# A change to a kernel

A Trainium2 kernel in raw Bass. Each change is traced through the code before it is run; then its result is given, and at the end why.

## The inputs

From the reference program:

~~~python
kernel_name = 'mk_audio_tower_d1_tok_audfeat512_r4_0e0c5d'
~~~

The reference program's inputs, by name, type and shape:

~~~text
x: float32 [128, 1024, 8]
L0_tok_W: float32 [128, 128]
L0_tok_b: float32 [128]
L0_tok_ln_g: float32 [128]
L0_tok_ln_b: float32 [128]
L0_tok_pos_emb: float32 [1, 511, 128]
L0_tok_type_emb: float32 [4, 128]
L0_attn_B_real: float32 [128, 128]
L0_attn_B_img: float32 [128, 128]
L0_attn_nu: float32 [128]
L0_attn_theta: float32 [128]
L0_attn_delta: float32 [128]
L0_attn_h0_real: float32 [128]
L0_attn_h0_img: float32 [128]
L0_ffn_gate_w: float32 [64, 128]
L0_ffn_w1: float32 [64, 128, 64]
L0_ffn_w3: float32 [64, 128, 64]
L0_ffn_w2: float32 [64, 64, 128]
L0_ffn_sw1: float32 [128, 128]
L0_ffn_sw3: float32 [128, 128]
L0_ffn_sw2: float32 [128, 128]
~~~

## The kernel

This version passes the check below. Parts that the changes do not touch are left out, as marked.

~~~python
from contextlib import ExitStack
import concourse.bass as bass
from concourse import mybir
F32 = mybir.dt.float32
F16 = mybir.dt.float16
BF16 = mybir.dt.bfloat16
U32 = mybir.dt.uint32
ALU = mybir.AluOpType
ACT = mybir.ActivationFunctionType
AX = mybir.AxisListType.X
B, D = 128, 128
STEPS = 511
NP = 512
C, PATCH, STRIDE = 8, 16, 8
SEG = STRIDE * C
FIRST = 128
GR, CH = 4, 16
NG = NP // GR
NC_A = FIRST // CH
NC = NP // CH
E, HID, CAP = 64, 64, 256
ROUTE_SCALE = 2.5
EPS = 1e-5
ROW = D + 4
ROWS = B * NP + CAP
FG = FIRST // GR + 1
HALF_PI = 1.5707963267948966
def wait(eng, sem, value):
    if isinstance(value, int) and value <= 0:
        return
    eng.wait_ge(sem, value)
def tower(nc, x, W, b, ln_g, ln_b, posA, pos, type_emb, Br, Bi, nu, theta, delta, h0r, h0i,
          gate_w, w13, w2, sw1, sw3, sw2, out):
    u_dram = nc.dram_tensor("u_dram", [128, FG, GR * 2 * 128], F32, kind="Internal").ap()
    h1_dram = nc.dram_tensor("h1_dram", [128, FG, GR * 128], F32, kind="Internal").ap()
    rT_dram = nc.dram_tensor("rT_dram", [NP - FIRST, 128], F32, kind="Internal").ap()
    x3_dram = nc.dram_tensor("x3_dram", [ROWS, ROW], F32, kind="Internal").ap()
    scratch = dict(u=u_dram, h1=h1_dram, rT=rT_dram, x3=x3_dram)
    with ExitStack() as ctx:
        def sb(name, shape, dt=F32):
            return ctx.enter_context(nc.sbuf_tensor(name, shape, dt))
# ... lines 42 to 50 left out
            top=sb("top", [128, 2, NP]),
            eps=sb("eps", [128, GR]), minus=sb("minus", [128, GR]),
            halfneg=sb("halfneg", [128, NP]),
            g2=sb("g2", [128, 2 * GR, 2, 128]),
        )
        setup(nc, keep, W, Br, Bi, nu, theta, delta, h0r, h0i)
        front(nc, keep, scratch, x, W, b, ln_g, ln_b, posA, type_emb)
        with ExitStack() as inner:
            A = inner.enter_context(nc.sbuf_tensor("A", [128, CH, 2, 128], F32))
            P = inner.enter_context(nc.sbuf_tensor("P", [128, NP - FIRST, 2], F32))
            keep["A"], keep["P"] = A, P
            between(nc, keep, scratch, pos)
            scan(nc, keep, scratch, pos, gate_w, sw1, sw3, sw2, out)
        routed(nc, keep, scratch, w13, w2, out)
def setup(nc, keep, W, Br, Bi, nu, theta, delta, h0r, h0i):
    ident, ones, turn, Bj = keep["ident"], keep["ones"], keep["turn"], keep["Bj"]
    colC, colS, decay, carry = keep["colC"], keep["colS"], keep["decay"], keep["carry"]
    with ExitStack() as ctx:
        def sb(name, shape, dt=F32):
            return ctx.enter_context(nc.sbuf_tensor(name, shape, dt))
        def sem(name):
            return keep["sems"].enter_context(nc.semaphore("c_" + name))
        cols = sb("cols", [128, 8])
# ... lines 74 to 79 left out
        ps = ctx.enter_context(nc.psum_tensor("s_ps", [128, 2, GR, 128], F32))
        psd = ctx.enter_context(nc.psum_tensor("s_psd", [128, 512], F32))
# ... lines 82 to 85 left out
        def _(sp):
            for i, v in enumerate((nu, theta, delta, h0r, h0i)):
                sp.dma_start(cols[:, i:i + 1], v.rearrange("(p a) -> p a", a=1)).then_inc(s_in, 16)
            sp.dma_start(Bw[:, 0, :], Br).then_inc(s_in, 16)
            sp.dma_start(Bw[:, 1, :], Bi).then_inc(s_in, 16)
            sp.wait_ge(s_in, 112)
        @block.gpsimd
        def _(pool):
            nc.gpsimd.memset(ident[:], 0.0).then_inc(s_id, 1)
            nc.gpsimd.memset(ones[:], 1.0).then_inc(s_id, 1)
            nc.gpsimd.memset(zeros[:], 0.0).then_inc(s_id, 1)
            nc.gpsimd.memset(keep["halfneg"][:], -0.5).then_inc(s_id, 1)
            nc.gpsimd.memset(keep["eps"][:], EPS)
            nc.gpsimd.memset(keep["minus"][:], -1.0)
            nc.gpsimd.memset(cols[:, 5:6], HALF_PI).then_inc(s_id, 1)
            pool.wait_ge(s_id, 5)
            nc.gpsimd.affine_select(out=ident[:], in_=ident[:], compare_op=ALU.not_equal, fill=1.0, base=0,
                                    pattern=[[-1, 128]], channel_multiplier=1).then_inc(s_id, 1)
        @block.scalar
        def _(act):
            act.wait_ge(s_in, 112)
            act.wait_ge(s_id, 5)
            nc.scalar.activation(cols[:, 6:7], cols[:, 0:1], ACT.Exp).then_inc(s_act, 1)
            act.wait_ge(s_act, 1)
            nc.scalar.activation(decay[:], cols[:, 6:7], ACT.Exp, scale=-1.0).then_inc(s_act, 1)
            nc.scalar.activation(colC[:, 1:2], cols[:, 1:2], ACT.Sin, bias=cols[:, 5:6]).then_inc(s_act, 1)
            nc.scalar.activation(colS[:, 1:2], cols[:, 1:2], ACT.Sin).then_inc(s_act, 1)
        @block.vector
        def _(dve):
            done = [0]
            def then(ins):
                done[0] += 1
                ins.then_inc(s_dve, 1)
                dve.wait_ge(s_dve, done[0])
# ... lines 120 to 167 left out
        def _(pe):
            pe.wait_ge(s_id, 6)
            pe.wait_ge(s_diag, 1)
            nc.tensor.matmul(psd[:, 0:128], ones[:], diag_delta[:], start=True, stop=True).then_inc(s_pd, 1)
            pe.wait_ge(s_diag, 2 * CH)
            for q in range(CH // GR):
                wait(pe, s_bcu, q)
                for p in range(2):
                    ins = nc.tensor.matmul(ps[:, p, :, :], ones[:], turn[:, q * GR:(q + 1) * GR, p, :],
                                           start=True, stop=True)
                ins.then_inc(s_bc, 1)
def front(nc, keep, scratch, x, W, b, ln_g, ln_b, posA, type_emb):
    ident, Bj, halfneg, base = keep["ident"], keep["Bj"], keep["halfneg"], keep["base"]
    L_H, L_STAT, L_V, L_U, L_OUT = 0, 1, 2, 3, 4
    used = []
    LAST = FG + L_OUT
    with ExitStack() as ctx:
        def sb(name, shape, dt=F32):
            return ctx.enter_context(nc.sbuf_tensor(name, shape, dt))
        def ps(name, shape):
            return ctx.enter_context(nc.psum_tensor(name, shape, F32))
        def sem(name):
            used.append(nc.alloc_semaphore(name="f_" + name))
            return used[-1]
        XW = (GR + 1) * SEG
# ... lines 193 to 223 left out
        HALF, BESSEL = range(2)
        KC = (0.5, 128.0 / 127.0)
# ... lines 226 to 238 left out
        def slots(eng, slot):
            for s in range(8):
                slot(s, s % 4)
            with eng.Fori(2, FIRST // CH) as c:
                for q in range(4):
                    slot(4 * c + q, q)
            for s in range(FIRST // GR, LAST):
                slot(s, s % 4)
        def live(s, lag):
            return not isinstance(s, int) or 0 <= s - lag < FG
        @block.sync
        def _(sp):
            sp.dma_start(Wp[:], W).then_inc(consts, 16)
            sp.dma_start(brow[:], b.rearrange("(a n) -> a n", a=1)).then_inc(consts, 16)
            sp.dma_start(lng[:], ln_g.partition_broadcast(128)).then_inc(consts, 16)
            sp.dma_start(lnb[:], ln_b.partition_broadcast(128)).then_inc(consts, 16)
            sp.wait_ge(pool_c, 2)
            for r in range(4):
                for i in range(GR):
                    sp.dma_start(rows[4 * i:4 * i + 4, r, i * 128:(i + 1) * 128], type_emb).then_inc(consts, 16)
            def slot(s, q):
                if live(s, L_V):
                    g = s - L_V
                    wait(sp, h1_ok, g + 1)
                    sp.dma_start(scratch["h1"][:, bass.ds(g, 1), :].rearrange("p a n -> p (a n)"),
                                 h1[:, (q - L_V) % 4, :, :].rearrange("p a n -> p (a n)")).then_inc(h1_out[(q - L_V) % 4], 16)
                if live(s, L_OUT):
                    g = s - L_OUT
                    wait(sp, u_sb, 2 * (g + 1))
                    sp.dma_start(scratch["u"][:, bass.ds(g, 1), :].rearrange("p a n -> p (a n)"),
                                 us[:, (q - L_OUT) % 2, :, :, :].rearrange("p a c n -> p (a c n)")).then_inc(u_out[(q - L_OUT) % 2], 16)
            slots(sp, slot)
            for i in range(4):
                sp.wait_ge(h1_out[i], 16 * ((FG - i + 3) // 4))
            for i in range(2):
                sp.wait_ge(u_out[i], 16 * ((FG - i + 1) // 2))
        @block.gpsimd
        def _(pool):
            nc.gpsimd.memset(rows[:], 0.0).then_inc(pool_c, 1)
            nc.gpsimd.memset(mask[:], 1.0).then_inc(pool_c, 1)
            for i, value in enumerate(KC):
                nc.gpsimd.memset(kc[:, i, :], value).then_inc(pool_c, 1)
            pool.wait_ge(pool_c, 2 + len(KC))
            pool.wait_ge(consts, 64 + 256)
            def inverse_std(mv, t, r, q2, stat, n, s1, s2, s3, s4):
                wait(pool, stat, 4 * n)
                nc.gpsimd.tensor_tensor(t[:, q2, 0, :], mv[:, q2, :, 1], keep["eps"][:], ALU.add).then_inc(s1, 1)
                nc.gpsimd.tensor_tensor(t[:, q2, 1, :], mv[:, q2, :, 0], keep["minus"][:], ALU.mult).then_inc(s2, 1)
                wait(pool, s1, n)
                nc.gpsimd.tensor_tensor(r[:, q2, 0, :], t[:, q2, 0, :], halfneg[:, 0:GR], ALU.pow).then_inc(s3, 1)
                wait(pool, s2, n)
                wait(pool, s3, n)
                nc.gpsimd.tensor_tensor(r[:, q2, 1, :], t[:, q2, 1, :], r[:, q2, 0, :], ALU.mult).then_inc(s4, 1)
            def slot(s, q):
                if live(s, L_V):
                    g, q2 = s - L_V, q % 2
                    wait(pool, xn_ok, 4 * (g - 1))
                    inverse_std(gmv, gt, gr, q2, gag, g + 1, gr1, gr2, gr3, gr4)
                if live(s, L_STAT):
                    g, q2 = s - L_STAT, (q - L_STAT) % 2
                    inverse_std(hmv, ht, hr, q2, hag, g + 1, hr1, hr2, hr3, hr4)
                    wait(pool, z_0, 4 * (g + 1))
                    wait(pool, z_2, g - 1)
                    nc.gpsimd.tensor_tensor(z1[:, q2, :, :], z0[:, q2, :, :],
                                            lng[:].unsqueeze(1).to_broadcast([128, GR, 128]), ALU.mult).then_inc(z_1, 1)
                    wait(pool, z_1, g + 1)
                    wait(pool, e_ok, g - 1)
                    nc.gpsimd.tensor_tensor(z2[:, q2, :, :], z1[:, q2, :, :],
                                            lnb[:].unsqueeze(1).to_broadcast([128, GR, 128]), ALU.add).then_inc(z_2, 1)
                if live(s, L_H):
                    q2 = q % 2
                    wait(pool, pag, 4 * (s + 1))
                    nc.gpsimd.tensor_tensor(tm[:, q2, 2, :], pmv[:, q2, :, 1], kc[:, BESSEL, :], ALU.mult).then_inc(std_ok, 1)
                    wait(pool, std_ok, 2 * s + 1)
                    wait(pool, tmk, 5 * (s - 1))
                    nc.gpsimd.tensor_tensor(tm[:, q2, 3, :], tm[:, q2, 2, :], kc[:, HALF, :], ALU.pow).then_inc(std_ok, 1)
            slots(pool, slot)
# ... lines 316 to 446 left out
        def _(pe):
            pe.wait_ge(consts, 64 + 256)
            def slot(s, q):
# ... lines 450 to 474 left out
                if live(s, L_V):
                    g, q2 = s - L_V, q % 2
                    pe.wait_ge(xn_ok, 4 * (g + 1))
                    wait(pe, xT_sb, g)
                    for i in range(GR):
                        ins = nc.tensor.transpose(p_xT[:, i * 128:(i + 1) * 128], xn[:, q2, i, :], ident[:])
                    ins.then_inc(xT_ps, 1)
                if live(s, L_U):
                    g, q2 = s - L_U, (q - L_U) % 2
                    wait(pe, xT_sb, g + 1)
                    wait(pe, u_sb, 2 * g)
                    for i in range(GR):
# ... lines 487 to 494 left out
def between(nc, keep, scratch, pos):
    ident, ones, Bj, base, A, P = (keep[k] for k in ("ident", "ones", "Bj", "base", "A", "P"))
    NB = NP - FIRST
    T = NB // 128
    with ExitStack() as ctx:
        def sb(name, shape, dt=F32):
            return ctx.enter_context(nc.sbuf_tensor(name, shape, dt))
        def ps(name, shape):
            return ctx.enter_context(nc.psum_tensor(name, shape, F32))
        def sem(name):
            return keep["sems"].enter_context(nc.semaphore("b_" + name))
# ... lines 506 to 513 left out
        R = sb("R", [128, T, 128])
        RT = sb("RT", [128, T, 128])
# ... lines 516 to 523 left out
        def _(sp):
            sp.dma_start(raw[:, 0:T, :], pos[FIRST:NP, :].rearrange("(t p) n -> p t n", p=128)).then_inc(pos_in, 16)
            sp.wait_ge(RT_ok, 1)
            sp.dma_start(scratch["rT"].rearrange("(t p) n -> p t n", p=128), RT[:]).then_inc(RT_out, 16)
            sp.wait_ge(RT_out, 16)
        @block.gpsimd
        def _(pool):
            nc.gpsimd.tensor_copy(raw[:, T, :], base[:]).then_inc(raw_ok, 1)
            pool.wait_ge(var_2, 1)
            nc.gpsimd.tensor_tensor(R[:].rearrange("p t n -> p (t n)"), var[:, 1, :], keep["halfneg"][:, 0:NB],
                                    ALU.pow).then_inc(R_ok, 1)
        @block.scalar
        def _(act):
            act.wait_ge(c_ps, 1)
            nc.scalar.activation(cT[:], p_c[:].rearrange("p (t n) -> p t n", n=128), ACT.Copy).then_inc(c_sb, 1)
            for q in range(4):
                act.wait_ge(A_ps, q + 1)
                nc.scalar.activation(A[:, 4 * q:4 * q + 4, :, :].rearrange("p a c n -> p (a c) n"), p_A[:, q % 2, :, :],
                                     ACT.Copy).then_inc(A_sb, 1)
            act.wait_ge(R_ps, 1)
            nc.scalar.activation(RT[:], p_c[:, 0:NB].rearrange("p (t n) -> p t n", n=128), ACT.Copy).then_inc(RT_ok, 1)
        @block.vector
        def _(dve):
            dve.wait_ge(pos_in, 16)
            dve.wait_ge(raw_ok, 1)
            for t in range(T + 1):
                nc.vector.bn_stats(bst[:, t, :], raw[:, t, :]).then_inc(st, 1)
            dve.wait_ge(st, T + 1)
            for t in range(T + 1):
                nc.vector.bn_aggr(bmv[:, t, :], bst[:, t, :]).then_inc(mv, 1)
            dve.wait_ge(mv, T + 1)
            for t in range(T + 1):
                nc.vector.tensor_scalar(cen[:, t, :], raw[:, t, :], bmv[:, t, 0:1], None, ALU.subtract).then_inc(cen_ok, 1)
            dve.wait_ge(c_sb, 1)
            nc.vector.tensor_scalar(twice[:], cT[:, T, :], 2.0, None, ALU.mult).then_inc(tw, 1)
            pT = cT[:, 0:T, :].rearrange("p t n -> p (t n)")
            nc.vector.tensor_tensor(sq[:], pT, pT, ALU.mult).then_inc(sq_ok, 1)
            dve.wait_ge(v_ps, 1)
            nc.vector.tensor_scalar(var[:, 0, :], p_v[:, 0:NB], 1.0 / D, bmv[:, T, 1:2], ALU.mult, ALU.add).then_inc(var_1, 1)
            dve.wait_ge(var_1, 1)
            nc.vector.tensor_scalar(var[:, 1, :], var[:, 0, :], 0.0, EPS, ALU.max, ALU.add).then_inc(var_2, 1)
            dve.wait_ge(P_ps, 1)
            view = P[:].rearrange("p (k j) c -> p j c k", j=CH)
            for h in range(2):
                nc.vector.tensor_copy(view[:, 8 * h:8 * h + 8, :, :],
                                      p_P[:, h, 0:8 * 2 * (NB // CH)].rearrange("p (j c k) -> p j c k", j=8, c=2)).then_inc(P_sb, 1)
        @block.tensor
        def _(pe):
            pe.wait_ge(cen_ok, T + 1)
            for t in range(T + 1):
                ins = nc.tensor.transpose(p_c[:, t * 128:(t + 1) * 128], cen[:, t, :], ident[:])
            ins.then_inc(c_ps, 1)
            pe.wait_ge(c_sb, 1)
            pe.wait_ge(tw, 1)
            pT = cT[:, 0:T, :].rearrange("p t n -> p (t n)")
            nc.tensor.matmul(p_v[:, 0:NB], twice[:], pT, start=True, stop=False)
            pe.wait_ge(sq_ok, 1)
            nc.tensor.matmul(p_v[:, 0:NB], ones[:], sq[:], start=False, stop=True).then_inc(v_ps, 1)
            for q in range(4):
                wait(pe, A_sb, q - 1)
                for i in range(4):
                    for c in range(2):
                        ins = nc.tensor.matmul(p_A[:, q % 2, 2 * i + c, :], Bj[:, 4 * q + i, c, :], cT[:, T, :],
                                               start=True, stop=True)
                ins.then_inc(A_ps, 1)
            K = NB // CH
            for j in range(CH):
                for c in range(2):
                    o = ((j % 8) * 2 + c) * K
                    ins = nc.tensor.matmul(p_P[:, j // 8, o:o + K], Bj[:, j, c, :],
                                           pT.rearrange("p (k j) -> p j k", j=CH)[:, j, :], start=True, stop=True)
            ins.then_inc(P_ps, 1)
            pe.wait_ge(R_ok, 1)
            for t in range(T):
                ins = nc.tensor.transpose(p_c[:, t * 128:(t + 1) * 128], R[:, t, :], ident[:])
            ins.then_inc(R_ps, 1)
def scan(nc, keep, scratch, pos, gate_w, sw1, sw3, sw2, out):
    ident, turn, decay, base, carry, g2, top, halfneg, A, P, colC, colS = (keep[k] for k in (
        "ident", "turn", "decay", "base", "carry", "g2", "top", "halfneg", "A", "P", "colC", "colS"))
    L_Y, L_H2, L_X3, L_FF, L_HS, L_OUT, L_ST = 1, 2, 3, 4, 5, 6, 7
    with ExitStack() as ctx:
        def sb(name, shape, dt=F32):
            return ctx.enter_context(nc.sbuf_tensor(name, shape, dt))
        def ps(name, shape):
            return ctx.enter_context(nc.psum_tensor(name, shape, F32))
        def sem(name):
            return keep["sems"].enter_context(nc.semaphore("m_" + name))
        gT = sb("gT", [128, E])
        w13 = sb("w13", [128, 2, 128])
        w2s = sb("w2s", [128, 128])
        gnat = sb("gnat", [E, 128])
        ub = sb("ub", [128, 4, GR, 2, 128])
        h1 = sb("h1b", [128, 4, GR, 128])
        posb = sb("posb", [128, 4, GR, 128])
        Rb = sb("Rb", [128, 4, GR, 128])
        ap_ = sb("ap_", [128, GR * 2, 128])
        tre = sb("tre", [128, 2, 128])
        h2 = sb("h2", [128, 4, GR, 128])
        st3 = sb("st3", [128, GR, 6])
        mv3 = sb("mv3", [128, 2, GR, 2])
        t3 = sb("t3", [128, 2, 2, GR])
        r3 = sb("r3", [128, 2, 2, GR])
        x3 = sb("x3", [128, 4, GR, ROW])
        xTs = sb("xTs", [128, 2, GR * 128])
        sa = sb("sa", [128, 2, GR * 128])
        hs = sb("hs", [128, 2, GR * 128])
        mx = sb("mx", [128, 4, GR, 8])
        ix = sb("ix", [128, 4, GR, 8], U32)
        ob = sb("ob", [128, 2, GR * 128])
        zr = sb("zr", [128, 2 * ROW])
        one8 = sb("one8", [128, GR, 2])
        p_y = ps("p_y", [128, 2, 512])
        p_xT, p_a, p_z, p_s = (ps(n, [128, 512]) for n in ("p_xT3", "p_a", "p_z", "p_s"))
        p_l = ps("p_l", [128, 2, 512])
        consts, prep, gt_ps, gt_sb, zeros_out = sem("consts"), sem("prep"), sem("gt_ps"), sem("gt_sb"), sem("zeros_out")
        u_in, h1_in, pos_in, R_in, x3_out = ([sem(f"{n}{i}") for i in range(4)] for n in ("u_in", "h1_in", "pos_in", "R_in", "x3_out"))
        o_out = [sem(f"o_out{i}") for i in range(2)]
        names = ("ap_ok u_pool h1_pool rec turned y_ps h2_ok bn ag r3a r3b r3c r3d x3_ok xT_ps xT_sb lg_ps a_ps z_ps "
                 "silu_ok hs_ok sh_ps out_ok mx_ok ix_ok aug").split()
        (ap_ok, u_pool, h1_pool, rec, turned, y_ps, h2_ok, bn, ag, r3a, r3b, r3c, r3d, x3_ok, xT_ps, xT_sb, lg_ps, a_ps,
         z_ps, silu_ok, hs_ok, sh_ps, out_ok, mx_ok, ix_ok, aug) = (sem(n) for n in names)
        block = ctx.enter_context(nc.Block())
        GA = FIRST // GR
        def slots(eng, slot, lag):
            for s in range(8):
                slot(s, s % 4, 0)
            with eng.Fori(2, NC_A) as c:
                for q in range(4):
                    slot(4 * c + q, q, 0)
            for s in range(GA, GA + 4):
                slot(s, s % 4, 1)
            with eng.Fori(NC_A + 1, NC) as c:
                for q in range(4):
                    slot(4 * c + q, q, 1)
            for s in range(NG, NG + lag):
                slot(s, s % 4, 1)
        def live(s, lag):
            return not isinstance(s, int) or 0 <= s - lag < NG
        @block.sync
        def _(sp):
            sp.dma_start(gnat[:], gate_w).then_inc(consts, 16)
            sp.dma_start(w13[:, 0, :], sw1).then_inc(consts, 16)
            sp.dma_start(w13[:, 1, :], sw3).then_inc(consts, 16)
            sp.dma_start(w2s[:], sw2).then_inc(consts, 16)
            sp.wait_ge(prep, 2)
            sp.dma_start(scratch["x3"][B * NP:ROWS, :].rearrange("(p a) n -> p (a n)", p=128), zr[:]).then_inc(zeros_out, 16)
            sp.dma_start(out[B * NP:ROWS, :].rearrange("(p a) n -> p (a n)", p=128), zr[:, 0:2 * D]).then_inc(zeros_out, 16)
            def slot(s, q, region):
                if region == 0:
                    wait(sp, rec, 4 * (s - 3))
                    sp.dma_start(ub[:, q, :, :, :].rearrange("p a c n -> p (a c n)"),
                                 scratch["u"][:, bass.ds(s, 1), :].rearrange("p a n -> p (a n)")).then_inc(u_in[q], 16)
                    wait(sp, h2_ok, s - 3)
                    sp.dma_start(h1[:, q, :, :].rearrange("p a n -> p (a n)"),
                                 scratch["h1"][:, bass.ds(s, 1), :].rearrange("p a n -> p (a n)")).then_inc(h1_in[q], 16)
                elif live(s, 0):
                    wait(sp, rec, 4 * (s - 3))
                    sp.dma_start(Rb[:, q, :, :].rearrange("p a n -> p (a n)"),
                                 scratch["rT"].rearrange("n b -> (n b)")[bass.ds((s - GA) * (GR * 128), GR * 128)]
                                 .partition_broadcast(128)).then_inc(R_in[q], 16)
                    wait(sp, h2_ok, s - 3)
                    sp.dma_start(posb[:, q, :, :].rearrange("p a n -> p (a n)"),
                                 pos.rearrange("n d -> (n d)")[bass.ds(s * (GR * 128), GR * 128)]
                                 .partition_broadcast(128)).then_inc(pos_in[q], 16)
            slots(sp, slot, 0)
            sp.wait_ge(zeros_out, 32)
        @block.gpsimd
        def _(pool):
            nc.gpsimd.memset(x3[:], 0.0).then_inc(prep, 1)
            nc.gpsimd.memset(zr[:], 0.0).then_inc(prep, 1)
            nc.gpsimd.memset(one8[:], 1.0).then_inc(prep, 1)
            pool.wait_ge(prep, 3)
            def slot(s, q, region):
                if region == 1 and live(s, 0):
                    n = s - GA
                    wait(pool, u_pool, n)
                    cols = P[:, bass.ds(n * GR, GR), :].rearrange("p a c -> p (a c)").unsqueeze(2).to_broadcast([128, 2 * GR, 128])
                    nc.gpsimd.tensor_tensor(ap_[:], A[:, 4 * q:4 * q + 4, :, :].rearrange("p a c n -> p (a c) n"), cols,
                                            ALU.add).then_inc(ap_ok, 1)
                    pool.wait_ge(R_in[q], 4 * (n - q) + 16)
                    wait(pool, rec, 4 * (s - 3))
                    wait(pool, ap_ok, n + 1)
                    nc.gpsimd.tensor_tensor(ub[:, q, :, :, :], ap_[:].rearrange("p (a c) n -> p a c n", c=2),
                                            Rb[:, q, :, :].unsqueeze(2).to_broadcast([128, GR, 2, 128]),
                                            ALU.mult).then_inc(u_pool, 1)
                    pool.wait_ge(pos_in[q], 4 * (n - q) + 16)
                    wait(pool, h2_ok, s - 3)
                    nc.gpsimd.tensor_tensor(h1[:, q, :, :], posb[:, q, :, :],
                                            base[:].unsqueeze(1).to_broadcast([128, GR, 128]), ALU.add).then_inc(h1_pool, 1)
                if live(s, L_X3):
                    g, q2 = s - L_X3, (q - L_X3) % 2
                    pool.wait_ge(ag, 4 * (g + 1))
                    nc.gpsimd.tensor_tensor(t3[:, q2, 0, :], mv3[:, q2, :, 1], keep["eps"][:], ALU.add).then_inc(r3a, 1)
                    nc.gpsimd.tensor_tensor(t3[:, q2, 1, :], mv3[:, q2, :, 0], keep["minus"][:], ALU.mult).then_inc(r3b, 1)
                    pool.wait_ge(r3a, g + 1)
                    wait(pool, x3_ok, 4 * (g - 1))
                    nc.gpsimd.tensor_tensor(r3[:, q2, 0, :], t3[:, q2, 0, :], halfneg[:, 0:GR], ALU.pow).then_inc(r3c, 1)
                    pool.wait_ge(r3b, g + 1)
                    pool.wait_ge(r3c, g + 1)
                    nc.gpsimd.tensor_tensor(r3[:, q2, 1, :], t3[:, q2, 1, :], r3[:, q2, 0, :], ALU.mult).then_inc(r3d, 1)
                if live(s, L_OUT):
                    g, r = s - L_OUT, (q - L_OUT) % 4
                    pool.wait_ge(ix_ok, 4 * (g + 1))
                    nc.gpsimd.tensor_tensor(x3[:, r, :, D:D + 2], mx[:, r, :, 0:2], one8[:], ALU.mult).then_inc(aug, 1)
                    nc.gpsimd.tensor_copy(x3[:, r, :, D + 2:D + 3], ix[:, r, :, 0:1]).then_inc(aug, 1)
                    nc.gpsimd.tensor_copy(top[:, :, bass.ds(g * GR, GR)], ix[:, r, :, 0:2].rearrange("p a k -> p k a")).then_inc(aug, 1)
            slots(pool, slot, L_OUT)
            pool.wait_ge(aug, 3 * NG)
            nc.gpsimd.memset(top[:, :, STEPS:NP], 99.0)
        @block.scalar
        def _(act):
            act.wait_ge(gt_ps, 1)
            nc.scalar.activation(gT[:], p_l[:, 0, 0:E], ACT.Copy).then_inc(gt_sb, 1)
            act.wait_ge(prep, 1)
            def slot(s, q, region):
                if live(s, L_OUT):
                    g, r = s - L_OUT, (q - L_OUT) % 4
                    act.wait_ge(aug, 3 * (g + 1))
                    act.dma_start(scratch["x3"][0:B * NP, :].rearrange("(b n) r -> b (n r)", b=128)[:, bass.ds(g * (GR * ROW), GR * ROW)],
                                  x3[:, r, :, :].rearrange("p a n -> p (a n)")).then_inc(x3_out[r], 16)
                if live(s, L_ST):
                    g, r = s - L_ST, (q - L_ST) % 2
                    act.wait_ge(out_ok, g + 1)
                    act.dma_start(out[0:B * NP, :].rearrange("(b n) r -> b (n r)", b=128)[:, bass.ds(g * (GR * D), GR * D)],
                                  ob[:, r, :]).then_inc(o_out[r], 16)
                if live(s, L_HS):
                    g, q2 = s - L_HS, (q - L_HS) % 2
                    act.wait_ge(a_ps, g + 1)
                    wait(act, hs_ok, g - 1)
                    nc.scalar.activation(sa[:, q2, :], p_a[:], ACT.Silu).then_inc(silu_ok, 1)
                if live(s, L_X3):
                    g, q2, r = s - L_X3, (q - L_X3) % 2, (q - L_X3) % 4
                    act.wait_ge(r3d, g + 1)
                    if not isinstance(s, int) or g >= 4:
                        act.wait_ge(x3_out[r], 4 * (g - r))
                    for i in range(GR):
                        nc.scalar.activation(x3[:, r, i, 0:D], h2[:, r, i, :], ACT.Identity,
                                             bias=r3[:, q2, 1, i:i + 1], scale=r3[:, q2, 0, i:i + 1]).then_inc(x3_ok, 1)
                    act.wait_ge(xT_ps, g + 1)
                    wait(act, z_ps, g - 1)
                    nc.scalar.activation(xTs[:, q2, :], p_xT[:], ACT.Copy).then_inc(xT_sb, 1)
            slots(act, slot, L_ST)
            for r in range(4):
                act.wait_ge(x3_out[r], 4 * NG)
            for r in range(2):
                act.wait_ge(o_out[r], 8 * NG)
        @block.vector
        def _(dve):
            def slot(s, q, region):
                if live(s, L_OUT):
                    g, r, o = s - L_OUT, (q - L_OUT) % 4, (q - L_OUT) % 2
                    dve.wait_ge(sh_ps, g + 1)
                    if not isinstance(s, int) or g >= 2:
                        dve.wait_ge(o_out[o], 8 * (g - o))
                    nc.vector.tensor_tensor(ob[:, o, :], h2[:, r, :, :].rearrange("p a n -> p (a n)"), p_s[:], ALU.add).then_inc(out_ok, 1)
                if live(s, L_HS):
                    g, q2 = s - L_HS, (q - L_HS) % 2
                    dve.wait_ge(silu_ok, g + 1)
                    dve.wait_ge(z_ps, g + 1)
                    dve.wait_ge(lg_ps, g + 1)
                    wait(dve, aug, 3 * (g - 3))
                    wait(dve, sh_ps, g - 1)
                    nc.vector.tensor_tensor(hs[:, q2, :], sa[:, q2, :], p_z[:], ALU.mult).then_inc(hs_ok, 1)
                if live(s, L_H2):
                    g, q2, r = s - L_H2, (q - L_H2) % 2, (q - L_H2) % 4
                    dve.wait_ge(y_ps, g + 1)
                    wait(dve, out_ok, g - 3)
                    if region == 0 or isinstance(s, int) and g < GA:
                        dve.wait_ge(h1_in[r], 4 * (g - r) + 16)
                    else:
                        dve.wait_ge(h1_pool, g + 1 - GA)
                    nc.vector.tensor_tensor(h2[:, r, :, :], p_y[:, q2, :].rearrange("p (a n) -> p a n", a=GR),
                                            h1[:, r, :, :], ALU.add).then_inc(h2_ok, 1)
                if live(s, 0) and q == 0 and not (isinstance(s, int) and s == 0):
                    dve.wait_ge(rec, 4 * s)
                    k = s - 4
                    last = g2[:, 2 * GR - 1, :, :]
                    nc.vector.tensor_scalar(tre[:, 0, :], last[:, 1, :], colS[:, CH:CH + 1], None, ALU.mult).then_inc(turned, 1)
                    nc.vector.tensor_scalar(tre[:, 1, :], last[:, 0, :], colS[:, CH:CH + 1], None, ALU.mult).then_inc(turned, 1)
                    dve.wait_ge(turned, k + 1)
                    nc.vector.scalar_tensor_tensor(out=carry[:, 0, :], in0=last[:, 0, :], scalar=colC[:, CH:CH + 1],
                                                   in1=tre[:, 0, :], op0=ALU.mult, op1=ALU.subtract).then_inc(turned, 1)
                    dve.wait_ge(turned, k + 2)
                    nc.vector.scalar_tensor_tensor(out=carry[:, 1, :], in0=last[:, 1, :], scalar=colC[:, CH:CH + 1],
                                                   in1=tre[:, 1, :], op0=ALU.mult, op1=ALU.add).then_inc(turned, 1)
                g5, half, r5 = s - L_HS, (q - L_HS) % 2, (q - L_HS) % 4
                g2_, q2, r2 = s - L_H2, (q - L_H2) % 2, (q - L_H2) % 4
                for i in range(GR):
                    lg = p_l[:, half, i * E:(i + 1) * E]
                    if live(s, L_HS):
                        nc.vector.max(mx[:, r5, i, :], lg).then_inc(mx_ok, 1)
                    if live(s, L_H2):
                        if i == 0:
                            dve.wait_ge(h2_ok, g2_ + 1)
                            wait(dve, r3d, g2_ - 1)
                        else:
                            wait(dve, bn, 4 * g2_ + i)
                    if live(s, L_HS):
                        dve.wait_ge(mx_ok, 4 * g5 + i + 1)
                    if live(s, L_H2):
                        nc.vector.bn_stats(st3[:, i, :], h2[:, r2, i, :]).then_inc(bn, 1)
                        if i:
                            nc.vector.bn_aggr(mv3[:, q2, i - 1, :], st3[:, i - 1, :]).then_inc(ag, 1)
                    if live(s, L_HS):
                        nc.vector.max_index(ix[:, r5, i, :], mx[:, r5, i, :], lg).then_inc(ix_ok, 1)
                    if i == GR - 1 and live(s, L_H2):
                        dve.wait_ge(bn, 4 * g2_ + GR)
                    if live(s, 0):
                        if i == 0:
                            if region == 0:
                                dve.wait_ge(u_in[q], 4 * (s - q) + 16)
                            else:
                                dve.wait_ge(u_pool, s + 1 - GA)
                            wait(dve, y_ps, s - 1)
                        wait(dve, rec, 4 * s + i)
# ... lines 839 to 890 left out
def routed(nc, keep, scratch, w13, w2, out):
    ident, top = keep["ident"], keep["top"]
    T = CAP // 128
    L_SEL, L_IDX, L_T, L_H, L_Y, L_SC = 0, 1, 3, 4, 5, 6
    U = 8
    with ExitStack() as ctx:
        def sb(name, shape, dt=F32):
            return ctx.enter_context(nc.sbuf_tensor("r_" + name, shape, dt))
        def ps(name, shape):
            return ctx.enter_context(nc.psum_tensor("r_" + name, shape, F32))
        def sem(name):
            return keep["sems"].enter_context(nc.semaphore("r_" + name))
# ... lines 903 to 910 left out
        before = sb("before", [128, 128])
# ... lines 912 to 918 left out
        S = sb("S", [128, 2, CAP], F16)
# ... lines 920 to 939 left out
        p_x, p_a, p_z, p_y = (ps(n, [128, 512]) for n in ("p_x", "p_a", "p_z", "p_y"))
# ... lines 941 to 947 left out
        def slots(eng, slot):
            for s in range(U):
                slot(s, s)
            with eng.Fori(1, E // U) as c:
                for q in range(U):
                    slot(U * c + q, q)
            for s in range(E, E + L_SC):
                slot(s, s % U)
        def live(s, lag):
            return not isinstance(s, int) or 0 <= s - lag < E
        @block.sync
        def _(sp):
            def slot(s, q):
                if live(s, 0):
                    wait(sp, z_ps, s - 3)
                    sp.dma_start(wr[:, q % 4, :], w13[bass.ds(s, 1), :, :].rearrange("a p n -> (a p) n")).then_inc(w_in[q % 4], 16)
                    wait(sp, y_ps, s - 3)
                    sp.dma_start(w2r[:, q % 4, :], w2[bass.ds(s, 1), :, :].rearrange("a p n -> (a p) n")).then_inc(w_in[q % 4], 16)
            slots(sp, slot)
        @block.gpsimd
        def _(pool):
            nc.gpsimd.iota(ecol[:], [[1, E]], base=0, channel_multiplier=0, allow_small_or_imprecise_dtypes=True).then_inc(iotas, 1)
            nc.gpsimd.iota(slot_row[:], [[1, CAP]], base=0, channel_multiplier=0, allow_small_or_imprecise_dtypes=True).then_inc(iotas, 1)
            nc.gpsimd.iota(slot_col[:], [[128, T]], base=0, channel_multiplier=1, allow_small_or_imprecise_dtypes=True).then_inc(iotas, 1)
            nc.gpsimd.iota(empty_row[:], [[128, T]], base=B * NP, channel_multiplier=1, allow_small_or_imprecise_dtypes=True).then_inc(iotas, 1)
            nc.gpsimd.iota(one_on[:], [[0, 1]], base=1, channel_multiplier=1, allow_small_or_imprecise_dtypes=True).then_inc(iotas, 1)
            nc.gpsimd.memset(before[:], 1.0).then_inc(iotas, 1)
            pool.wait_ge(iotas, 6)
            nc.gpsimd.tensor_copy(rowp1[:], one_on[:]).then_inc(iotas, 1)
            nc.gpsimd.tensor_scalar(slot_half[:], slot_col[:], 0.5, None, ALU.add).then_inc(iotas, 1)
            nc.gpsimd.affine_select(out=before[:], in_=before[:], compare_op=ALU.is_gt, fill=0.0, base=0,
                                    pattern=[[1, 128]], channel_multiplier=-1).then_inc(iotas, 1)
            last_row = pool.to_reg(ROWS - 1)
            def slot(s, q):
                if live(s, L_SC):
                    g, r = s - L_SC, (q - L_SC) % U
                    pool.wait_ge(ys_ok, T * (g + 1))
                    wait(pool, added, 16 * T * g)
                    pool.sem_inc(passed, 1)
                    for t in range(T):
                        nc.gpsimd.indirect_dma_start(out, bass.IndirectOffsetOnAxis(ap=ridx[:, r, t:t + 1], axis=0),
                                                     ys[:, r % 2, t, :], None, bounds_check=last_row, oob_is_err=True,
                                                     compute_op=ALU.add).then_inc(added, 16)
                if live(s, L_IDX):
                    g, r = s - L_IDX, (q - L_IDX) % U
                    wait(pool, w_ok, g - U + 1)
                    pool.wait_ge(ridx_ok, g + 1)
                    pool.sem_inc(passed, 1)
                    for t in range(T):
                        nc.gpsimd.indirect_dma_start(xg[:, r, t, :], None, scratch["x3"],
                                                     bass.IndirectOffsetOnAxis(ap=ridx[:, r, t:t + 1], axis=0),
                                                     bounds_check=last_row, oob_is_err=True).then_inc(gathered[r], 16)
            slots(pool, slot)
            pool.wait_ge(added, 16 * T * E)
        @block.scalar
        def _(act):
            act.wait_ge(iotas, 9)
            def slot(s, q):
                if live(s, L_IDX):
                    g = s - L_IDX
                    act.wait_ge(sel_ps, g + 1)
                    wait(act, n1, g - 1)
                    nc.scalar.activation(sg_junk[:], p_n[1][:], ACT.Sign, bias=slot_half[:, 1:2], scale=-1.0,
                                         accum_out=signs[:, (q - 1) % 2:(q - 1) % 2 + 1]).then_inc(cnt1, 1)
                if live(s, L_H):
                    g, q2 = s - L_H, q % 2
                    act.wait_ge(a_ps, g + 1)
                    wait(act, asg_ok, g - 1)
                    nc.scalar.activation(sg[:, q2, :], p_a[0:HID, 0:CAP], ACT.Sigmoid).then_inc(sg_ok, 1)
                if live(s, L_T):
                    g, q2, r = s - L_T, (q - L_T) % 2, (q - L_T) % U
                    act.wait_ge(gathered[r], 4 * (g - r) + 16 * T)
                    wait(act, w_ok, g - 1)
                    nc.scalar.activation(sv[:, q2, :, :], xg[:, r, :, D:D + 2], ACT.Sigmoid).then_inc(sv_ok, 1)
                    act.wait_ge(T_ps, g + 1)
                    wait(act, z_ps, g - 1)
                    nc.scalar.activation(xT[:, q2, :], p_x[:, 0:CAP], ACT.Copy).then_inc(T_sb, 1)
                if live(s, L_Y):
                    g, q2 = s - L_Y, (q - L_Y) % 2
                    act.wait_ge(y_ps, g + 1)
                    act.wait_ge(w_ok, g + 1)
                    wait(act, added, 16 * T * (g - 1))
                    for t in range(T):
                        nc.scalar.activation(ys[:, q2, t, :], p_y[:, t * D:(t + 1) * D], ACT.Identity,
                                             scale=wgt[:, q2, t:t + 1]).then_inc(ys_ok, 1)
            slots(act, slot)
# ... lines 1034 to 1112 left out
        def _(pe):
            pe.wait_ge(iotas, 9)
            pe.wait_ge(tot_ok, 1)
            nc.tensor.matmul(p_b[:, 0:E], before[:], tot[:], start=True, stop=True).then_inc(exc_ps, 1)
            pe.wait_ge(exc_ok, 3)
            def slot(s, q):
                if live(s, L_SEL):
                    q2 = q % 2
                    pe.wait_ge(S_ok, s + 1)
                    wait(pe, cnt0, s)
                    wait(pe, cnt1, s)
                    wait(pe, fl, s)
                    for t in range(T):
                        St = S[:, q2, t * 128:(t + 1) * 128]
                        nc.tensor.matmul(p_n[t][:], St, cnt[:, bass.ds(s, 1), :].rearrange("p a n -> p (a n)"), start=True, stop=False)
                        nc.tensor.matmul(p_n[t][:], St, exc16[:, bass.ds(s, 1)].to_broadcast([128, NP]), start=False, stop=True)
                        ins = nc.tensor.matmul(p_b[:, t:t + 1], St, rowp1[:], start=True, stop=True)
                    ins.then_inc(sel_ps, 1)
                if live(s, L_Y):
                    g, q2 = s - L_Y, (q - L_Y) % 2
                    pe.wait_ge(h_ok, g + 1)
                    wait(pe, ys_ok, T * g)
                    for t in range(T):
                        ins = nc.tensor.matmul(p_y[:, t * D:(t + 1) * D], hh[:, q2, t * 128:(t + 1) * 128], w2r[:, (q - L_Y) % 4, :],
                                               start=True, stop=True)
                    ins.then_inc(y_ps, 1)
                if live(s, L_T):
                    g, q2, r = s - L_T, (q - L_T) % 2, (q - L_T) % U
                    pe.wait_ge(gathered[r], 4 * (g - r) + 16 * T)
                    wait(pe, T_sb, g)
                    for t in range(T):
                        ins = nc.tensor.transpose(p_x[:, t * 128:(t + 1) * 128], xg[:, r, t, 0:D], ident[:])
                    ins.then_inc(T_ps, 1)
                    pe.wait_ge(T_sb, g + 1)
                    pe.wait_ge(w_in[r % 4], 8 * (g - r % 4) + 32)
                    wait(pe, asg_ok, g)
                    nc.tensor.matmul(p_a[0:HID, 0:CAP], wr[:, r % 4, 0:HID], xT[:, q2, :], start=True, stop=True).then_inc(a_ps, 1)
                    wait(pe, h_ok, g)
                    nc.tensor.matmul(p_z[0:HID, 0:CAP], wr[:, r % 4, HID:2 * HID], xT[:, q2, :], start=True, stop=True).then_inc(z_ps, 1)
            slots(pe, slot)
def kernel(**inputs):
# ... lines 1154 to 1173 left out
    for name, v in arrays.items():
        v = np.ascontiguousarray(v)
        fed[f"in_{name}"] = v
        args.append(nc.dram_tensor(f"in_{name}", v.shape, mybir.dt.from_np(v.dtype), kind="ExternalInput").ap())
    out = nc.dram_tensor("out_rows", (ROWS, D), F32, kind="ExternalOutput").ap()
# ... lines 1179 to 1182 left out
~~~

## The check

Each version is built for the chip and then run in the instruction-level simulator with its race detector on. The run must end, and the outputs must be finite and agree with the reference within bounds. A version can fail by a data race, a semaphore race, a deadlock, NaN or inf, wrong values, a read of memory that it has not written, or a refusal by the build. The simulator fills memory that was never written with NaN and refuses most reads of bytes that still belong to an earlier tile.

## Change 1, to the kernel above

~~~diff
--- before.py
+++ after.py
@@ -600,7 +600,7 @@
 def scan(nc, keep, scratch, pos, gate_w, sw1, sw3, sw2, out):
     ident, turn, decay, base, carry, g2, top, halfneg, A, P, colC, colS = (keep[k] for k in (
         "ident", "turn", "decay", "base", "carry", "g2", "top", "halfneg", "A", "P", "colC", "colS"))
-    L_Y, L_H2, L_X3, L_FF, L_HS, L_OUT, L_ST = 1, 2, 3, 4, 5, 6, 7
+    L_Y, L_H2, L_X3, L_FF, L_HS, L_OUT, L_ST = 1, 2, 3, 4, 5, 6, 8
     with ExitStack() as ctx:
         def sb(name, shape, dt=F32):
             return ctx.enter_context(nc.sbuf_tensor(name, shape, dt))
@@ -616,7 +616,7 @@
         h1 = sb("h1b", [128, 4, GR, 128])
         posb = sb("posb", [128, 4, GR, 128])
         Rb = sb("Rb", [128, 4, GR, 128])
-        ap_ = sb("ap_", [128, GR * 2, 128])
+        ap_ = sb("ap_", [128, 2, GR * 2, 128])
         tre = sb("tre", [128, 2, 128])
         h2 = sb("h2", [128, 4, GR, 128])
         st3 = sb("st3", [128, GR, 6])
@@ -631,19 +631,20 @@
         ix = sb("ix", [128, 4, GR, 8], U32)
         ob = sb("ob", [128, 2, GR * 128])
         zr = sb("zr", [128, 2 * ROW])
-        one8 = sb("one8", [128, GR, 2])
+        none = sb("none", [128, 2, NP - STEPS])
         p_y = ps("p_y", [128, 2, 512])
         p_xT, p_a, p_z, p_s = (ps(n, [128, 512]) for n in ("p_xT3", "p_a", "p_z", "p_s"))
         p_l = ps("p_l", [128, 2, 512])
         consts, prep, gt_ps, gt_sb, zeros_out = sem("consts"), sem("prep"), sem("gt_ps"), sem("gt_sb"), sem("zeros_out")
         u_in, h1_in, pos_in, R_in, x3_out = ([sem(f"{n}{i}") for i in range(4)] for n in ("u_in", "h1_in", "pos_in", "R_in", "x3_out"))
         o_out = [sem(f"o_out{i}") for i in range(2)]
-        names = ("ap_ok u_pool h1_pool rec turned y_ps h2_ok bn ag r3a r3b r3c r3d x3_ok xT_ps xT_sb lg_ps a_ps z_ps "
+        names = ("ap_ok ap_act u_pool h1_pool rec turned y_ps h2_ok bn ag r3a r3b r3c r3d x3_ok xT_ps xT_sb lg_ps a_ps z_ps "
                  "silu_ok hs_ok sh_ps out_ok mx_ok ix_ok aug").split()
-        (ap_ok, u_pool, h1_pool, rec, turned, y_ps, h2_ok, bn, ag, r3a, r3b, r3c, r3d, x3_ok, xT_ps, xT_sb, lg_ps, a_ps,
+        (ap_ok, ap_act, u_pool, h1_pool, rec, turned, y_ps, h2_ok, bn, ag, r3a, r3b, r3c, r3d, x3_ok, xT_ps, xT_sb, lg_ps, a_ps,
          z_ps, silu_ok, hs_ok, sh_ps, out_ok, mx_ok, ix_ok, aug) = (sem(n) for n in names)
         block = ctx.enter_context(nc.Block())
         GA = FIRST // GR
+        ACT_STEPS = 3
         def slots(eng, slot, lag):
             for s in range(8):
                 slot(s, s % 4, 0)
@@ -669,7 +670,7 @@
             sp.dma_start(scratch["x3"][B * NP:ROWS, :].rearrange("(p a) n -> p (a n)", p=128), zr[:]).then_inc(zeros_out, 16)
             sp.dma_start(out[B * NP:ROWS, :].rearrange("(p a) n -> p (a n)", p=128), zr[:, 0:2 * D]).then_inc(zeros_out, 16)
             def slot(s, q, region):
-                if region == 0:
+                if region == 0 and live(s, 0):
                     wait(sp, rec, 4 * (s - 3))
                     sp.dma_start(ub[:, q, :, :, :].rearrange("p a c n -> p (a c n)"),
                                  scratch["u"][:, bass.ds(s, 1), :].rearrange("p a n -> p (a n)")).then_inc(u_in[q], 16)
@@ -685,25 +686,39 @@
                     sp.dma_start(posb[:, q, :, :].rearrange("p a n -> p (a n)"),
                                  pos.rearrange("n d -> (n d)")[bass.ds(s * (GR * 128), GR * 128)]
                                  .partition_broadcast(128)).then_inc(pos_in[q], 16)
-            slots(sp, slot, 0)
+                if live(s, L_ST):
+                    g = s - L_ST
+                    sp.wait_ge(aug, 3 * (g + 1))
+                    sp.dma_start(scratch["x3"][0:B * NP, :].rearrange("(b n) r -> b (n r)", b=128)[:, bass.ds(g * (GR * ROW), GR * ROW)],
+                                 x3[:, (q - L_ST) % 4, :, :].rearrange("p a n -> p (a n)")).then_inc(x3_out[(q - L_ST) % 4], 16)
+                    sp.wait_ge(out_ok, g + 1)
+                    sp.dma_start(out[0:B * NP, :].rearrange("(b n) r -> b (n r)", b=128)[:, bass.ds(g * (GR * D), GR * D)],
+                                 ob[:, (q - L_ST) % 2, :]).then_inc(o_out[(q - L_ST) % 2], 16)
+            slots(sp, slot, L_ST)
             sp.wait_ge(zeros_out, 32)
+            for r in range(4):
+                sp.wait_ge(x3_out[r], 4 * NG)
+            for r in range(2):
+                sp.wait_ge(o_out[r], 8 * NG)
         @block.gpsimd
         def _(pool):
             nc.gpsimd.memset(x3[:], 0.0).then_inc(prep, 1)
             nc.gpsimd.memset(zr[:], 0.0).then_inc(prep, 1)
-            nc.gpsimd.memset(one8[:], 1.0).then_inc(prep, 1)
+            nc.gpsimd.memset(none[:], 99.0).then_inc(prep, 1)
             pool.wait_ge(prep, 3)
             def slot(s, q, region):
                 if region == 1 and live(s, 0):
                     n = s - GA
-                    wait(pool, u_pool, n)
-                    cols = P[:, bass.ds(n * GR, GR), :].rearrange("p a c -> p (a c)").unsqueeze(2).to_broadcast([128, 2 * GR, 128])
-                    nc.gpsimd.tensor_tensor(ap_[:], A[:, 4 * q:4 * q + 4, :, :].rearrange("p a c n -> p (a c) n"), cols,
-                                            ALU.add).then_inc(ap_ok, 1)
+                    wait(pool, u_pool, n - 1)
+                    k = GR - ACT_STEPS
+                    cols = P[:, bass.ds(n * GR + ACT_STEPS, k), :].rearrange("p a c -> p (a c)").unsqueeze(2).to_broadcast([128, 2 * k, 128])
+                    nc.gpsimd.tensor_tensor(ap_[:, q % 2, 2 * ACT_STEPS:, :], A[:, GR * q + ACT_STEPS:GR * (q + 1), :, :]
+                                            .rearrange("p a c n -> p (a c) n"), cols, ALU.add).then_inc(ap_ok, 1)
                     pool.wait_ge(R_in[q], 4 * (n - q) + 16)
                     wait(pool, rec, 4 * (s - 3))
                     wait(pool, ap_ok, n + 1)
-                    nc.gpsimd.tensor_tensor(ub[:, q, :, :, :], ap_[:].rearrange("p (a c) n -> p a c n", c=2),
+                    wait(pool, ap_act, 2 * ACT_STEPS * (n + 1))
+                    nc.gpsimd.tensor_tensor(ub[:, q, :, :, :], ap_[:, q % 2, :, :].rearrange("p (a c) n -> p a c n", c=2),
                                             Rb[:, q, :, :].unsqueeze(2).to_broadcast([128, GR, 2, 128]),
                                             ALU.mult).then_inc(u_pool, 1)
                     pool.wait_ge(pos_in[q], 4 * (n - q) + 16)
@@ -721,36 +736,13 @@
                     pool.wait_ge(r3b, g + 1)
                     pool.wait_ge(r3c, g + 1)
                     nc.gpsimd.tensor_tensor(r3[:, q2, 1, :], t3[:, q2, 1, :], r3[:, q2, 0, :], ALU.mult).then_inc(r3d, 1)
-                if live(s, L_OUT):
-                    g, r = s - L_OUT, (q - L_OUT) % 4
-                    pool.wait_ge(ix_ok, 4 * (g + 1))
-                    nc.gpsimd.tensor_tensor(x3[:, r, :, D:D + 2], mx[:, r, :, 0:2], one8[:], ALU.mult).then_inc(aug, 1)
-                    nc.gpsimd.tensor_copy(x3[:, r, :, D + 2:D + 3], ix[:, r, :, 0:1]).then_inc(aug, 1)
-                    nc.gpsimd.tensor_copy(top[:, :, bass.ds(g * GR, GR)], ix[:, r, :, 0:2].rearrange("p a k -> p k a")).then_inc(aug, 1)
-            slots(pool, slot, L_OUT)
-            pool.wait_ge(aug, 3 * NG)
-            nc.gpsimd.memset(top[:, :, STEPS:NP], 99.0)
+            slots(pool, slot, L_X3)
         @block.scalar
         def _(act):
             act.wait_ge(gt_ps, 1)
             nc.scalar.activation(gT[:], p_l[:, 0, 0:E], ACT.Copy).then_inc(gt_sb, 1)
             act.wait_ge(prep, 1)
             def slot(s, q, region):
-                if live(s, L_OUT):
-                    g, r = s - L_OUT, (q - L_OUT) % 4
-                    act.wait_ge(aug, 3 * (g + 1))
-                    act.dma_start(scratch["x3"][0:B * NP, :].rearrange("(b n) r -> b (n r)", b=128)[:, bass.ds(g * (GR * ROW), GR * ROW)],
-                                  x3[:, r, :, :].rearrange("p a n -> p (a n)")).then_inc(x3_out[r], 16)
-                if live(s, L_ST):
-                    g, r = s - L_ST, (q - L_ST) % 2
-                    act.wait_ge(out_ok, g + 1)
-                    act.dma_start(out[0:B * NP, :].rearrange("(b n) r -> b (n r)", b=128)[:, bass.ds(g * (GR * D), GR * D)],
-                                  ob[:, r, :]).then_inc(o_out[r], 16)
-                if live(s, L_HS):
-                    g, q2 = s - L_HS, (q - L_HS) % 2
-                    act.wait_ge(a_ps, g + 1)
-                    wait(act, hs_ok, g - 1)
-                    nc.scalar.activation(sa[:, q2, :], p_a[:], ACT.Silu).then_inc(silu_ok, 1)
                 if live(s, L_X3):
                     g, q2, r = s - L_X3, (q - L_X3) % 2, (q - L_X3) % 4
                     act.wait_ge(r3d, g + 1)
@@ -762,11 +754,28 @@
                     act.wait_ge(xT_ps, g + 1)
                     wait(act, z_ps, g - 1)
                     nc.scalar.activation(xTs[:, q2, :], p_xT[:], ACT.Copy).then_inc(xT_sb, 1)
-            slots(act, slot, L_ST)
-            for r in range(4):
-                act.wait_ge(x3_out[r], 4 * NG)
-            for r in range(2):
-                act.wait_ge(o_out[r], 8 * NG)
+                if live(s, 0) and region == 1:
+                    n = s - GA
+                    wait(act, u_pool, n - 1)
+                    for i in range(ACT_STEPS):
+                        for c in range(2):
+                            nc.scalar.activation(ap_[:, q % 2, 2 * i + c, :], A[:, GR * q + i, c, :], ACT.Identity,
+                                                 bias=P[:, bass.ds(n * GR + i, 1), c]).then_inc(ap_act, 1)
+                if live(s, L_FF):
+                    g, q2 = s - L_FF, (q - L_FF) % 2
+                    act.wait_ge(a_ps, g + 1)
+                    wait(act, hs_ok, g - 1)
+                    nc.scalar.activation(sa[:, q2, :], p_a[:], ACT.Silu).then_inc(silu_ok, 1)
+                if live(s, L_HS):
+                    g, r = s - L_HS, (q - L_HS) % 4
+                    act.wait_ge(ix_ok, 4 * (g + 1))
+                    nc.scalar.activation(x3[:, r, :, D:D + 2], mx[:, r, :, 0:2], ACT.Copy).then_inc(aug, 1)
+                    nc.scalar.activation(x3[:, r, :, D + 2:D + 3], ix[:, r, :, 0:1], ACT.Copy).then_inc(aug, 1)
+                    nc.scalar.activation(top[:, :, bass.ds(g * GR, GR)], ix[:, r, :, 0:2].rearrange("p a k -> p k a"),
+                                         ACT.Copy).then_inc(aug, 1)
+            slots(act, slot, L_HS)
+            act.wait_ge(aug, 3 * NG)
+            nc.scalar.activation(top[:, :, STEPS:NP], none[:], ACT.Copy)
         @block.vector
         def _(dve):
             def slot(s, q, region):
~~~

### Trace

1. The hunks in order.
   - `L_ST` goes from 7 to 8.
   - `ap_` becomes `[128, 2, GR * 2, 128]`, two slots of 8 rows.
   - `one8` is replaced by `none` `[128, 2, NP - STEPS]` = `[128, 2, 1]`.
   - Semaphore `ap_act` and constant `ACT_STEPS = 3` are added.
   - The sync queue takes over the stores of `x3` and `ob` at lag 8, and `slots(sp, slot, L_ST)` runs longer. The final waits on `x3_out` and `o_out` move there.
   - GpSimd now memsets `none`. It adds only step 3 of each group into `ap_` rows 6 and 7, and waits on `ap_act` before the multiply by `Rb`. Its `aug` block goes, and its lag becomes `L_X3`.
   - ScalarE loses both stores. It gains six `ap_` activations per group, Silu at lag 4 instead of 5, and the three `aug` writes at lag 5. It also writes the final 99.0 into `top`.

2. Trips of `slots`, with `GA` = 32, `NC_A` = 8, `NC` = 32 and `NG` = 128. Static slots are 0..7 in region 0. The first loop covers 8..31. Static slots 32..35 are region 1. The second loop covers 36..127, followed by the tail.
   - For the sync stores, `live(s, 8)` is false for 0..7, and slot 8 gives g = 0. The tail 128..135 gives g = 120..127, so every group is stored.
   - `(q - 8) % 4` is q, which equals g mod 4. The `ob` index is g mod 2. The indices agree.

3. Store counts. Does `act.wait_ge(x3_out[r], 4 * (g - r))` still match? Each store adds 16, and slot r is stored once every four groups, so (g - r)/4 earlier stores give 4(g - r). At g = 4, r = 0 the wait is 16, met by the store of group 0 on sync slot 8. The final values 4 * 128 = 512 and 8 * 128 = 1024 equal 32 and 64 stores of 16. The counts hold.

4. Does moving the stores to sync create a cycle in region 0?
   - ScalarE slot s (group s-3) waits for the store of group s-7, which is on sync slot s+1.
   - Sync slot s+1 first waits `rec` 4(s-2) and `h2_ok` s-2, served by VectorE slots s-3 and s-1. It then waits `aug` for group s-7 (ScalarE slot s-2) and `out_ok` for group s-7 (VectorE slot s-1).
   - VectorE slot s-1 needs `silu_ok` of group s-6, now on ScalarE slot s-2. It also needs `o_out` of group s-9, on sync slot s-1.
   - Every printed dependency leads to a smaller slot. The rest of VectorE's slot and most of PE's code are left out and unchanged by the diff. No cycle shows here.

5. The moved `aug` writes. ScalarE waits `ix_ok` 4(g+1) for g = s-5. VectorE's last `max_index` for that group is in its slot s, and that slot needs Silu of group s-5 from ScalarE slot s-1.
   - `mx` for group g is complete because `mx_ok` is awaited by VectorE before each `max_index`.
   - The outputs go to `x3[..., D:D+3]` and `top`, both SBUF, as float32. VectorE holds back before reusing `mx` and `ix` through `wait(dve, aug, 3 * (g - 3))`.
   - This part closes in region 0.

6. Operand legality. `bias=P[:, bass.ds(n * GR + i, 1), c]` is a `[128, 1]` per-partition operand in SBUF, a form the Trainium skill's ScalarE page allows. `ap_` and `A` are SBUF, which ScalarE reads and writes. `none` is written under that name by GpSimd. No remaining printed line uses `one8`.

7. The split add, at the first region 1 slot, s = 32, n = 0, q = 0. GpSimd's slot, in code order:
   - `wait(pool, u_pool, n - 1)` has the value -1 and is skipped.
   - The add of step 3 increments `ap_ok` to 1.
   - `R_in[0]` must reach 16, which sync supplies at slot 32.
   - `rec` must reach 116, which VectorE supplies at slot 28.
   - `ap_ok` must reach 1, which it does.
   - `wait(pool, ap_act, 2 * ACT_STEPS * (n + 1))` demands 6.
   - After that come the multiply, `h1`, and only then `if live(s, L_X3)`, whose last line increments `r3d` for g = 29.

8. Who raises `ap_act` to 6? The only increments are ScalarE's six activations under `if live(s, 0) and region == 1`. Region 1 begins at s = 32, so the count is 0 on arrival there. Those activations stand after the `if live(s, L_X3)` block of the same ScalarE slot.

9. Can ScalarE get through that earlier block? At s = 32 it has g = 29 and begins with `act.wait_ge(r3d, g + 1)`, which is 30. GpSimd increments `r3d` once per group at slot g + 3, so after its slot 31 it has served groups 0..28, and the value is 29. The thirtieth increment belongs to GpSimd slot 32, after its wait on `ap_act`.

10. Could either wait be passed some other way?
    - `wait` drops only integer values of zero or less, and 6 is neither.
    - `r3d` is incremented by one printed line only, in GpSimd's stream. The diff touches none of the omitted lines of `scan`, so none of them can increment the new `ap_act`.
    - Each engine has its own instruction stream, and the waits stand in program order on each. GpSimd cannot run its `r3` lines before its wait. ScalarE cannot run its `ap_` activations before its own.
    - GpSimd therefore waits for ScalarE, and ScalarE for GpSimd, on every schedule.

11. Other places, briefly.
    - `ap_` has two slots. `u_pool` n - 1 releases the slot last used by group n - 2, on both engines, and the disjoint rows 0..5 and 6..7 do not overlap.
    - The final write to `top` waits `aug` 384, which covers VectorE's and ScalarE's earlier work. `none` was written before GpSimd's first `r3` result, on which ScalarE depends.
    - None of this gives a fault that precedes slot 32.

12. Weighing. Region 0 shows no printed race or illegal operand. At slot 32, GpSimd holds at `ap_act` >= 6 while ScalarE holds at `r3d` >= 30, and each increment lies behind the other's wait. VectorE then lacks `u_pool` for group 32, and the run stops. The forecast is a deadlock, certain on every schedule.

Verdict before the run: it deadlocks (chance of passing: 3 in 100).

### Result

The version deadlocked.

~~~text
DeadlockException: Deadlock detected!
simulate(): machine quiescent with 6 timeline(s) still parked — deadlock:
  Core 0: ACT waits for PL, PL waits for ACT.
  The program has branches, so an instruction said to be still to come may never run.
  Core 0: ACT is stuck at I-3883 (EventSemaphore, just before kernel.py:752): m_r3d (Sem168) is 29 and must be >= 30. PL I-3450 (TensorTensor, kernel.py:738) would add 1, but comes 8 instructions after I-3438, where PL is stuck; 10 more instructions would add to it.
  Core 0: PL is stuck at I-3438 (TensorTensor, kernel.py:721): m_ap_act (Sem156) is 0 and must be >= 6. ACT I-3891 (Activation, kernel.py:762) would add 1, but comes 7 instructions after I-3883, where ACT is stuck; 47 more instructions would add to it.
  Core 0: PE is stuck at I-5977 (EventSemaphore, just before kernel.py:897): m_x3_ok (Sem169) is 116 and must be >= 120. ACT I-3884 (Activation, kernel.py:752) would add 1, but comes 1 instruction after I-3883, where ACT is stuck; 43 more instructions would add to it.
  Core 0: SP is stuck at I-3122 (DMACopy, kernel.py:686): m_h2_ok (Sem162) is 31 and must be >= 32. DVE I-5000 (TensorTensor, kernel.py:804) would add 1, but comes 29 instructions after I-4959, where DVE is stuck; 8 more instructions would add to it.
  Core 0: DVE is stuck at I-4959 (EventSemaphore, just before kernel.py:852): m_u_pool (Sem157) is 0 and must be >= 1. PL I-3438 (TensorTensor, kernel.py:721) would add 1, but PL is stuck at it; 7 more instructions would add to it.
~~~

## Trying a fix

Steps 7 to 9 found it: ACT holds at `m_r3d` 29 of 30, PL at `m_ap_act` 0 of 6, each increment behind the other's wait. A repair must issue ScalarE's six activations before its `r3d` wait; they need only `u_pool` from two groups earlier.

~~~diff
--- before.py
+++ after.py
@@ -744,15 +744,4 @@
             act.wait_ge(prep, 1)
             def slot(s, q, region):
-                if live(s, L_X3):
-                    g, q2, r = s - L_X3, (q - L_X3) % 2, (q - L_X3) % 4
-                    act.wait_ge(r3d, g + 1)
-                    if not isinstance(s, int) or g >= 4:
-                        act.wait_ge(x3_out[r], 4 * (g - r))
-                    for i in range(GR):
-                        nc.scalar.activation(x3[:, r, i, 0:D], h2[:, r, i, :], ACT.Identity,
-                                             bias=r3[:, q2, 1, i:i + 1], scale=r3[:, q2, 0, i:i + 1]).then_inc(x3_ok, 1)
-                    act.wait_ge(xT_ps, g + 1)
-                    wait(act, z_ps, g - 1)
-                    nc.scalar.activation(xTs[:, q2, :], p_xT[:], ACT.Copy).then_inc(xT_sb, 1)
                 if live(s, 0) and region == 1:
                     n = s - GA
@@ -762,4 +751,15 @@
                             nc.scalar.activation(ap_[:, q % 2, 2 * i + c, :], A[:, GR * q + i, c, :], ACT.Identity,
                                                  bias=P[:, bass.ds(n * GR + i, 1), c]).then_inc(ap_act, 1)
+                if live(s, L_X3):
+                    g, q2, r = s - L_X3, (q - L_X3) % 2, (q - L_X3) % 4
+                    act.wait_ge(r3d, g + 1)
+                    if not isinstance(s, int) or g >= 4:
+                        act.wait_ge(x3_out[r], 4 * (g - r))
+                    for i in range(GR):
+                        nc.scalar.activation(x3[:, r, i, 0:D], h2[:, r, i, :], ACT.Identity,
+                                             bias=r3[:, q2, 1, i:i + 1], scale=r3[:, q2, 0, i:i + 1]).then_inc(x3_ok, 1)
+                    act.wait_ge(xT_ps, g + 1)
+                    wait(act, z_ps, g - 1)
+                    nc.scalar.activation(xTs[:, q2, :], p_xT[:], ACT.Copy).then_inc(xT_sb, 1)
                 if live(s, L_FF):
                     g, q2 = s - L_FF, (q - L_FF) % 2
~~~

ScalarE slot s now raises `ap_act` after only its slot s-1 and GpSimd's slot s-2, so GpSimd reaches `r3d`. ScalarE ends each slot on `ix_ok`, which VectorE raises after its `u_pool` wait, so the next group's increments stay ordered. No count or space changes. The risk is a fault in region 1 or the tail that the deadlock hid, perhaps through omitted PE lines; it looks small. Chance of passing: 87 in 100.

The patched version passed the check.

The run confirms that the cycle is gone and that the check finds no second fault behind it; the patched version was not run on a chip. The patch cures the fault and keeps the whole change. It gives up only issuing `L_X3` before that slot's six activations. The "must" before the patch is too strong: moving GpSimd's `L_X3` block ahead of its `ap_act` wait would break this cycle too, but it was not tried. On "raises after its `u_pool` wait": the first of four `ix_ok` increments precedes it; ScalarE awaits the fourth.

## Why change 1 failed

Two in-order engines stop for good when each waits for an increment that stands behind the other's wait. In the first kernel GpSimd did the whole add itself, so it needed nothing from ScalarE's current slot before `r3d`.

A chip would hang too: the code fixes each engine's order, and the Trainium skill's page on debugging hangs lists unsatisfiable semaphore waits as a cause.

The trace in hindsight. Steps 7 to 9 decided it, and the run bore them out. Step 12's `u_pool` shortage is the DVE line.

One false step: step 4 says "Every printed dependency leads to a smaller slot". Its own first line sends ScalarE slot s to sync slot s+1, a larger one, and ScalarE's `r3d` wait is met in GpSimd's same slot s. Its conclusion for region 0 still stands: the run reached slot 32. Step 4 also says that most of PE's code and the rest of VectorE's slot are left out; of `scan`, all of PE's code is.

The patched version keeps the moved stores and `aug` writes of steps 3 to 5, so the check found no fault in them.

To carry over. When part of one engine's work moves to a second engine, write out both engines' order within one slot. Check that the first does not wait for the moved work before the signal that the second awaits ahead of that work.
